# Regrouping the one-hot blocks, the position table and the token layout of the expert coefficient stage by pairs of tokens

A Trainium2 kernel in raw Bass, reviewed for correctness before it was run.

## The reference

~~~python
import numpy as np
import jax
import jax.numpy as jnp
def _softmax(x, axis=-1):
    return jax.nn.softmax(x, axis=axis)
def _gelu(x):
    return jax.nn.gelu(x, approximate=True)
def _silu(x):
    return jax.nn.silu(x)
def _sigmoid(x):
    return jax.nn.sigmoid(x)
def _layernorm(x, axis=-1, eps=1e-05):
    m = jnp.mean(x, axis=axis, keepdims=True)
    v = jnp.var(x, axis=axis, keepdims=True)
    return (x - m) / jnp.sqrt(v + eps)
def _scatter_add(tgt, idx, src, axis=0):
    return tgt.at[idx].add(src)
def _segment_sum(src, seg, n):
    return jax.ops.segment_sum(src, seg, n)
kernel_name = 'mk_xattn_ffn_d1_seqx_r4_768578'
def setup_inputs(seed: int=0):
    np.random.seed(seed)
    _w = jnp.asarray
    def _rec_inputs():
        import jax
        import jax.numpy as jnp
        _rk = jax.random.key(seed)
        x = -0.0002928 + 1 * jax.random.normal(jax.random.fold_in(_rk, 1), (4, 512, 256), jnp.float32)
        _lenS = 512 - jax.random.randint(jax.random.fold_in(_rk, 7), (4,), 0, max(1, 512 // 4) + 1, jnp.int32)
        _lenS2 = 512 - jax.random.randint(jax.random.fold_in(_rk, 8), (4,), 0, max(1, 512 // 4) + 1, jnp.int32)
        _ctx_1024P = jax.random.normal(jax.random.fold_in(_rk, 11), (4, 16, 256), jnp.float32)
        _ctx_1024c = jax.random.dirichlet(jax.random.fold_in(_rk, 511), 0.3 * jnp.ones((16,), jnp.float32), (4, 512))
        _ctx_1024t = jnp.einsum('bsk,bkd->bsd', _ctx_1024c, _ctx_1024P)
        _ctx_1024t = _ctx_1024t * jax.lax.rsqrt(jnp.mean(jnp.square(_ctx_1024t)) + 1e-12) * 0.953939
        ctx_1024 = -1.39393e-06 + 0.999914 * (_ctx_1024t + 0.3 * jax.random.normal(jax.random.fold_in(_rk, 611), (4, 512, 256), jnp.float32))
        return (x, ctx_1024)
    x, ctx_1024 = _rec_inputs()
    def _L0_xattn_setup():
        import jax, jax.numpy as jnp
        import numpy as np
        H = 16
        D_MODEL = 256
        D_K = D_MODEL // H
        def _split_heads(x, B, S):
            return x.reshape(B, S, H, D_K).transpose(0, 2, 1, 3)
        key = jax.random.key(seed)
        ks = jax.random.split(key, 11)
        B, S, D = (2, 512, D_MODEL)
        sc = 1.0 / np.sqrt(D)
        return {'query': jax.random.normal(ks[0], (B, S, D), jnp.float32), 'key': jax.random.normal(ks[1], (B, S, D), jnp.float32), 'value': jax.random.normal(ks[2], (B, S, D), jnp.float32), 'Wq': jax.random.normal(ks[3], (D, D), jnp.float32) * sc, 'bq': jnp.zeros((D,), jnp.float32), 'Wk': jax.random.normal(ks[4], (D, D), jnp.float32) * sc, 'bk': jnp.zeros((D,), jnp.float32), 'Wv': jax.random.normal(ks[5], (D, D), jnp.float32) * sc, 'bv': jnp.zeros((D,), jnp.float32), 'Wo': jax.random.normal(ks[6], (D, D), jnp.float32) * sc, 'bo': jnp.zeros((D,), jnp.float32)}
    _L0_xattn_all = _L0_xattn_setup()
    _L0_xattn_in = {k: v for k, v in _L0_xattn_all.items() if k in ('Wq', 'bq', 'Wk', 'bk', 'Wv', 'bv', 'Wo', 'bo')}
    del _L0_xattn_all
    def _L0_ffn_setup():
        import jax, jax.numpy as jnp
        import numpy as np
        EPS = 1e-05
        HEADS = 8
        DIM_KEY = 128
        K = 16
        NUM_KEYS = 64
        key = jax.random.key(seed)
        ks = jax.random.split(key, 5)
        B, T, D = (1, 256, 256)
        x = jax.random.normal(ks[0], (B, T, D), dtype=jnp.float32)
        norm_w = jnp.ones((D,), dtype=jnp.float32)
        wq = jax.random.normal(ks[1], (D, DIM_KEY * HEADS * 2), dtype=jnp.float32) * 0.02
        keys = jax.random.normal(ks[2], (HEADS, NUM_KEYS, 2, DIM_KEY), dtype=jnp.float32) * 0.02
        expert_down = jax.random.normal(ks[3], (NUM_KEYS * NUM_KEYS, D), dtype=jnp.float32) * 0.02
        expert_up = jax.random.normal(ks[4], (NUM_KEYS * NUM_KEYS, D), dtype=jnp.float32) * 0.02
        return {'x': x, 'norm_w': norm_w, 'wq': wq, 'keys': keys, 'expert_down': expert_down, 'expert_up': expert_up}
    _L0_ffn_all = _L0_ffn_setup()
    _L0_ffn_in = {k: v for k, v in _L0_ffn_all.items() if k in ('norm_w', 'wq', 'keys', 'expert_down', 'expert_up')}
    del _L0_ffn_all
    return {'x': x, 'ctx_1024': ctx_1024, 'L0_xattn_Wq': _L0_xattn_in['Wq'], 'L0_xattn_bq': _L0_xattn_in['bq'], 'L0_xattn_Wk': _L0_xattn_in['Wk'], 'L0_xattn_bk': _L0_xattn_in['bk'], 'L0_xattn_Wv': _L0_xattn_in['Wv'], 'L0_xattn_bv': _L0_xattn_in['bv'], 'L0_xattn_Wo': _L0_xattn_in['Wo'], 'L0_xattn_bo': _L0_xattn_in['bo'], 'L0_ffn_norm_w': _L0_ffn_in['norm_w'], 'L0_ffn_wq': _L0_ffn_in['wq'], 'L0_ffn_keys': _L0_ffn_in['keys'], 'L0_ffn_expert_down': _L0_ffn_in['expert_down'], 'L0_ffn_expert_up': _L0_ffn_in['expert_up']}
def reference(x, ctx_1024, L0_xattn_Wq, L0_xattn_bq, L0_xattn_Wk, L0_xattn_bk, L0_xattn_Wv, L0_xattn_bv, L0_xattn_Wo, L0_xattn_bo, L0_ffn_norm_w, L0_ffn_wq, L0_ffn_keys, L0_ffn_expert_down, L0_ffn_expert_up):
    import jax
    import jax.numpy as jnp
    def _L0_xattn_ref(query, key, value, Wq, bq, Wk, bk, Wv, bv, Wo, bo):
        import jax, jax.numpy as jnp
        import numpy as np
        H = 16
        D_MODEL = 256
        D_K = D_MODEL // H
        def _split_heads(x, B, S):
            return x.reshape(B, S, H, D_K).transpose(0, 2, 1, 3)
        B, S, D = query.shape
        q = _split_heads(query @ Wq + bq, B, S)
        k = _split_heads(key @ Wk + bk, B, key.shape[1])
        v = _split_heads(value @ Wv + bv, B, value.shape[1])
        scores = jnp.einsum('bhqd,bhkd->bhqk', q, k) / jnp.sqrt(jnp.asarray(D_K, q.dtype))
        p_attn = jax.nn.softmax(scores, axis=-1)
        x = jnp.einsum('bhqk,bhkd->bhqd', p_attn, v)
        x = x.transpose(0, 2, 1, 3).reshape(B, S, H * D_K)
        return x @ Wo + bo
    def _L0_ffn_ref(x, norm_w, wq, keys, expert_down, expert_up):
        import jax, jax.numpy as jnp
        import numpy as np
        EPS = 1e-05
        HEADS = 8
        DIM_KEY = 128
        K = 16
        NUM_KEYS = 64
        B, T, D = x.shape
        inv = jax.lax.rsqrt(jnp.mean(x * x, axis=-1, keepdims=True) + EPS)
        x_norm = x * inv * norm_w
        q = (x_norm @ wq).reshape(B, T, HEADS, 2, DIM_KEY)
        sim = jnp.einsum('bthpd,hkpd->pbthk', q, keys)
        s1, i1 = jax.lax.top_k(sim[0], K)
        s2, i2 = jax.lax.top_k(sim[1], K)
        all_idx = (i1[..., :, None] * NUM_KEYS + i2[..., None, :]).reshape(B, T, HEADS, K * K)
        all_scores = (s1[..., :, None] + s2[..., None, :]).reshape(B, T, HEADS, K * K)
        final_scores, pk = jax.lax.top_k(all_scores, K)
        final_idx = jnp.take_along_axis(all_idx, pk, axis=-1)
        wd = expert_down[final_idx]
        wu = expert_up[final_idx]
        hidden = jnp.einsum('btd,bthkd->bthk', x_norm, wd)
        hidden = jax.nn.gelu(hidden, approximate=False)
        hidden = hidden * jax.nn.relu(final_scores)
        out = jnp.einsum('bthk,bthkd->btd', hidden, wu)
        return out
    x = x + _L0_xattn_ref(_layernorm(x, axis=-1), ctx_1024, ctx_1024, L0_xattn_Wq, L0_xattn_bq, L0_xattn_Wk, L0_xattn_bk, L0_xattn_Wv, L0_xattn_bv, L0_xattn_Wo, L0_xattn_bo)
    x = x + _L0_ffn_ref(_layernorm(x, axis=-1), L0_ffn_norm_w, L0_ffn_wq, L0_ffn_keys, L0_ffn_expert_down, L0_ffn_expert_up)
    return x
_drawn_inputs = setup_inputs
def setup_inputs(seed=0):
    import zlib
    import numpy as np
    out = dict(_drawn_inputs(seed))
    spreads = {'L0_xattn_bq': (0.0, 0.382),
     'L0_xattn_bk': (0.0, 0.8),
     'L0_xattn_bv': (0.0, 0.1),
     'L0_xattn_bo': (0.0, 0.1),
     'L0_ffn_norm_w': (1.0, 0.6)}
    factors = {'L0_ffn_wq': 5.106,
     'L0_ffn_keys': 5.09,
     'L0_ffn_expert_down': 5.131,
     'L0_ffn_expert_up': 5.021}
    for name, (base, spread) in spreads.items():
        noise = np.random.default_rng([zlib.crc32(name.encode()), seed]).standard_normal(out[name].shape)
        drawn = base * np.exp(spread * noise) if base else spread * noise
        out[name] = jnp.asarray(drawn.astype(out[name].dtype))
    for name, factor in factors.items():
        out[name] = (out[name] * factor).astype(out[name].dtype)
    return out
~~~

## The kernel before

This version passed the check below.

Parts that the change does not touch are left out, as marked.

~~~python
import numpy as np
import concourse.bass as bass
from concourse import mybir
from contextlib import ExitStack
F32 = mybir.dt.float32
BF16 = mybir.dt.bfloat16
I32 = mybir.dt.int32
U32 = mybir.dt.uint32
ALU = mybir.AluOpType
ACT = mybir.ActivationFunctionType
AX = mybir.AxisListType
B, S, D = 4, 512, 256
NT = B * S
P = 128
KD = D // P
H, DK = 16, 16
HG = 4
NG = B * H // HG
TB = S // P
NSLOT = 6
QPART = (0, 0, 1, 1, 0, 2)
KPART = (0, 1, 0, 1, 2, 0)
SK = NSLOT * DK
MR = 2
EPS = 1e-5
FH, NK, TOPK = 8, 64, 16
NE = NK * NK
HP = FH * 2
JL = NE // P
TILES = NT // P
CH = 2
TC = CH * P
TK = 16
BPT = P // TK
ROWS = [TOPK // (a + 1) for a in range(TOPK)]
NC = sum(ROWS)
SEGS = []
for _a, _n in enumerate(ROWS):
    if SEGS and SEGS[-1][2] == _n:
        SEGS[-1] = (SEGS[-1][0], SEGS[-1][1] + 1, _n, SEGS[-1][3])
    else:
        SEGS.append((_a, 1, _n, sum(ROWS[:_a])))
GONE = float(np.float32(-3.0e38))
PBITS, LOW = 25, 6
class Arena:
    def __init__(self, tensor, words):
        self.tensor, self.words, self.at = tensor, words, 0
    def take(self, words, dt=F32):
# ... lines 49 to 51 left out
        v = self.tensor[:, a:a + words]
        return v if dt == F32 else v.bitcast(dt)
def build(nc, x, ctx_in, Wq, bq, Wk, bk, Wv, bv, Wo, bo, norm_w, wq, keys, down, up, out):
    ctx = ExitStack()
    with ctx:
        def sem(name):
            return ctx.enter_context(nc.semaphore(name))
        parts_d = nc.dram_tensor("parts_d", (B, 2, 3, D, S), BF16, kind="Internal").ap()
        mrow_d = nc.dram_tensor("mrow_d", (NG, MR * HG, S), BF16, kind="Internal").ap()
        x1_d = nc.dram_tensor("x1_d", (NT, D), F32, kind="Internal").ap()
        xn_d = nc.dram_tensor("xn_d", (P, KD, NT + P), F32, kind="Internal").ap()
        downT_d = nc.dram_tensor("downT_d", (P, KD, JL, P), F32, kind="Internal").ap()
        tok_d = nc.dram_tensor("tok_d", (TILES * P, 5 * P), BF16, kind="Internal").ap()
        WORDS = 53200
        mem = Arena(ctx.enter_context(nc.sbuf_tensor("mem", [P, WORDS], F32)), WORDS)
        psum = [ctx.enter_context(nc.psum_tensor(f"bank{i}", [P, 512], F32)) for i in range(8)]
# ... lines 68 to 72 left out
        s16 = mem.take(HP * TOPK).rearrange("p (h c n) -> p h c n", h=FH, c=2)
        i16 = mem.take(HP * TOPK, I32).rearrange("p (h c n) -> p h c n", h=FH, c=2)
        i64 = mem.take(FH * TOPK, I32).rearrange("p (h n) -> p h n", h=FH)
        gate = mem.take(2)
        one = mem.take(1)
        k64 = mem.take(1, I32)
        left = [mem.take(NK) for _ in range(2)]
        cand, c1, wkey, ikey = (mem.take(FH * NC).rearrange("p (h n) -> p h n", h=FH) for _ in range(4))
        cidx = mem.take(FH * NC, I32).rearrange("p (h n) -> p h n", h=FH)
        pcode = mem.take(FH * NC, I32).rearrange("p (h n) -> p h n", h=FH)
        best = mem.take(FH * 16).rearrange("p (h n) -> p h n", h=FH)
        kA, kB = (mem.take(FH * TOPK).rearrange("p (h n) -> p h n", h=FH) for _ in range(2))
        wA, wB, eH, eL = (mem.take(P, I32) for _ in range(4))
        wf = mem.take(P)
        wres = mem.take(P)
        tok = mem.take(5 * P // 2, BF16).rearrange("p (c n) -> p c n", c=5)
        tokS = mem.take(5 * P // 2, BF16).rearrange("p (c t) -> p c t", c=5)
        iota = mem.take(P * TK // 2, BF16).rearrange("p (c t) -> p c t", c=P)
        mark = mem.at
        x_sb = [mem.take(TB * D).rearrange("p (t d) -> p t d", t=TB) for _ in range(3)]
        c_sb = [mem.take(TB * D).rearrange("p (t d) -> p t d", t=TB) for _ in range(2)]
        xn_sb = mem.take(TB * D).rearrange("p (t d) -> p t d", t=TB)
        xT = mem.take(KD * S).rearrange("p (k t) -> p k t", k=KD)
        cT = mem.take(KD * S).rearrange("p (k t) -> p k t", k=KD)
        proj = [mem.take(S) for _ in range(2)]
        rest = mem.take(S)
        part = [mem.take(3 * S // 2, BF16).rearrange("p (c t) -> p c t", c=3) for _ in range(2)]
        qst = [mem.take(HG * S // 2, BF16).rearrange("p (h t) -> p h t", h=HG) for _ in range(4)]
        kst = [mem.take(HG * S // 2, BF16).rearrange("p (h t) -> p h t", h=HG) for _ in range(4)]
        v_sb = [mem.take(TB * H * 32).rearrange("p (t h c) -> p t h c", t=TB, h=H) for _ in range(2)]
        p_sb = [mem.take(HG * S).rearrange("p (h t) -> p h t", h=HG) for _ in range(3)]
        oT = [mem.take(S) for _ in range(2)]
        attn = mem.take(TB * D).rearrange("p (t d) -> p t d", t=TB)
# ... lines 106 to 127 left out
        chain = [mem.take(CH) for _ in range(6)]
        dn_sb = [mem.take(2 * D).rearrange("p (j d) -> p j d", j=2) for _ in range(2)]
        dT = [mem.take(KD * 2 * P).rearrange("p (k j e) -> p k j e", k=KD, j=2) for _ in range(2)]
        wq_sb = [mem.take(KD * 2 * P).rearrange("p (k n) -> p k n", k=KD) for _ in range(2)]
        ky_sb = [mem.take(2 * P).rearrange("p (c d) -> p c d", c=2) for _ in range(2)]
        wqT = mem.take(2 * KD * P).rearrange("p (c k f) -> p c k f", c=2, k=KD)
        kyT = mem.take(2 * NK).rearrange("p (c n) -> p c n", c=2)
        mem.at = mark
        downT = mem.take(KD * JL * P).rearrange("p (k j e) -> p k j e", k=KD, j=JL)
        up_sb = mem.take(JL * D).rearrange("p (j d) -> p j d", j=JL)
        coef = [mem.take(JL * TC).rearrange("p (j t) -> p j t", j=JL) for _ in range(2)]
        xm = [mem.take(KD * TC).rearrange("p (k t) -> p k t", k=KD) for _ in range(2)]
        oh = [mem.take(P * TK // 2, BF16).rearrange("p (c t) -> p c t", c=P) for _ in range(2)]
        oj = [mem.take(JL * TK // 2, BF16).rearrange("p (c t) -> p c t", c=JL) for _ in range(2)]
        ow = [mem.take(3 * JL * TK // 2, BF16).rearrange("p (w c t) -> p w c t", w=3, c=JL) for _ in range(2)]
        gm = [mem.take(2 * TC).rearrange("p (j t) -> p j t", j=2) for _ in range(4)]
        tokT = [mem.take(5 * P // 2, BF16).rearrange("p (c t) -> p c t", c=5) for _ in range(4)]
        outT = mem.take(KD * TC).rearrange("p (k t) -> p k t", k=KD)
        xr = mem.take(CH * D).rearrange("p (t d) -> p t d", t=CH)
        SLOTS = NG + 5
        NA = 6
        TASKS = ([("search", h) for h in range(FH)] + [("candidates", 0)] + [("choose", s) for s in range(4)] +
                 [("keys", 0)] + [("extract", s) for s in range(4)])
        def spread(n_tiles, first, steps):
            n = n_tiles * len(TASKS)
            return [(first + t * (steps - first) // n, t // len(TASKS), *TASKS[t % len(TASKS)]) for t in range(n)]
        def choice_start(tile):
            return 2 * HG + 2 * tile
        choice = {}
        for _t in range(NA):
# ... lines 158 to 162 left out
        for g in range(SLOTS):
# ... lines 164 to 179 left out
            if g % 2 == 0 and g >= choice_start(0):
# ... lines 181 to 183 left out
                if 1 <= tile <= NA:
                    ev.append((6, "tok", tile - 1))
            if g < JL // 2:
                ev.append((7, "down", g))
            if g < HP // 2:
# ... lines 189 to 193 left out
        def place(name, index):
            e = order[(name, index)]
            return e % 2, e // 2, psum[6 + e % 2]
        def wait_taken(eng, name, index):
            bank, n, _ = place(name, index)
# ... lines 199 to 234 left out
        HBN = 8
# ... lines 236 to 295 left out
        OWN = [q for q in range(16) if q % 3 != 0]
# ... lines 297 to 304 left out
        def at_least(eng, s, value):
            if isinstance(value, int) and value <= 0:
                return
            eng.wait_ge(s, value)
        class Steps:
            def __init__(self, eng, s):
                self.eng, self.s, self.n = eng, s, 0
            def count(self, instruction):
                instruction.then_inc(self.s, 1)
                self.n += 1
                return self.n
            def after(self, n):
                self.eng.wait_ge(self.s, n)
# ... lines 318 to 332 left out
        def on(k, lo, hi):
            return k is None or lo <= k <= hi
        FEW = 5
        def walk(k0, n_slots, t0, n_tiles, kk0):
            tasks = spread(n_tiles, 0, 16 * n_slots)
            if kk0 == -1:
                tasks = [(16 * n // FEW if n < FEW else 16 + 32 * (n - FEW) // (len(tasks) - FEW), *tasks[n][1:])
                         for n in range(len(tasks))]
            turned = t0 - 2 if kk0 in (None, 6) else t0 - 1
            for x in range(16 * n_slots):
                sl = x // 16
                kk = None if kk0 is None else kk0 + sl
                par = (0 if kk0 is None else kk0) + sl
                now = {"tasks": [(t0 + t, kind, i) for s, t, kind, i in tasks if s == x],
                       "fetch": [t0 + (t + 1) for s, t, kind, i in tasks if s == x and (kind, i) == ("search", 4)],
                       "mult": [(t0 + (t + 1), x - s) for s, t, kind, i in tasks
                                if x - s in (0, 1) and (kind, i) == ("choose", 3)],
                       "turn": [t0 + t for s, t, kind, i in tasks if s + 3 == x and (kind, i) == ("extract", 3)]}
                if x == 2 and kk0 in (None, 6):
                    now["turn"].insert(0, t0 - 1)
                if now["turn"]:
                    turned = now["turn"][-1]
                now["turned"] = turned
                yield x % 16, k0 + sl, par % 2, kk, now
        def back(k, par, kk, q, lag):
            q -= lag
            if q >= 0:
                return k, par, kk, q
            return k - 1, 1 - par, None if kk is None else kk - 1, q + 16
        block = ctx.enter_context(nc.Block())
        @block.sync
        def _(sp):
            for w, src in zip(w_sb, (Wq, Wk, Wv, Wo)):
                sp.dma_start(w, src.rearrange("(k p) n -> p k n", p=P)).then_inc(w_ld, 16)
            for n, src in enumerate((bq, bk)):
                for k in range(KD):
                    sp.dma_start(bqk[:, n, k:k + 1], src[k * P:(k + 1) * P].rearrange("(p o) -> p o", o=1)).then_inc(w_ld, 16)
            for k in range(KD):
                sp.dma_start(nw[:, k:k + 1], norm_w[k * P:(k + 1) * P].rearrange("(p o) -> p o", o=1)).then_inc(w_ld, 16)
            for n, src in enumerate((bv, bo)):
                sp.dma_start(brow[0:1, n * D:(n + 1) * D], src.rearrange("(o n) -> o n", o=1)).then_inc(w_ld, 16)
            def load_x(b):
# ... lines 375 to 399 left out
            def load_setup(n):
                if n < JL // 2:
                    if n >= 2:
                        wait_taken(sp, "down", n - 2)
                    src = down.rearrange("(p j) d -> p j d", j=JL)
                    sp.dma_start(dn_sb[n % 2], src[:, 2 * n:2 * n + 2, :]).then_inc(dn_ld[n % 2], 16)
                if n < HP // 2:
# ... lines 407 to 417 left out
                sp.dma_start(xn_d[:, :, rows], xnT[e]).then_inc(xn_wr[e], 16)
                if n == HBN - 1:
                    sp.dma_start(xn_d[:, :, NT:NT + P], xnT[e][:, :, TC - P:TC]).then_inc(xn_wr[e], 16)
            def load_sim_input(tile):
                if not isinstance(tile, int) or tile > 0:
                    sim_filled(sp, tile - 1)
                sp.dma_start(xs, xn_d[:, :, bass.ds(tile * P, P)]).then_inc(xs_ld, 16)
            def store_choice(tile):
                if isinstance(tile, int) and tile < NA:
                    wait_taken(sp, "tok", tile)
                else:
                    sp.wait_ge(tok_ev, tile - (NA - 1))
                sp.dma_start(tok_d[bass.ds(tile * P, P), :], tokS.rearrange("p c t -> p (c t)")).then_inc(tok_wr, 16)
            load_x(0)
            load_x(1)
            load_setup(0)
            load_setup(1)
            for n in range(4):
                store_parts(0, n)
            load_stacks(0)
            for g in range(SLOTS):
                b, r = g // HG, g % HG
                if 1 <= g <= NG:
                    relay_max(g - 1)
                if g + 1 < NG:
# ... lines 443 to 449 left out
                if r == 3 and b >= 1:
                    store_half(b - 1, 0)
                    store_half(b - 1, 1)
                if g < JL // 2:
                    wait_taken(sp, "down", g)
                    sp.dma_start(downT_d[:, :, 2 * g:2 * g + 2, :], dT[g % 2]).then_inc(dT_wr[g % 2], 16)
# ... lines 456 to 463 left out
                sp.wait_ge(s, 16 * B)
            sp.wait_ge(xn_wr[1], 16 * (B + 1))
            for s in dT_wr:
                sp.wait_ge(s, 16 * (JL // 4))
            sp.wait_ge(tok_wr, 16 * NA)
            sp.sem_inc(phase, 1)
            sp.wait_ge(phase, 5)
            def load_choice(tile, r):
                if isinstance(tile, int):
                    block_weighed(sp, (tile - 3) * BPT - 1)
                    block_weighed(sp, (tile - 3) * BPT - 2)
                sp.wait_ge(tok_wr, (tile + 1) * 16)
                sp.dma_start(tokT[r].rearrange("p c t -> p (c t)"), tok_d[bass.ds(tile * P, P), :]).then_inc(tokT_ld[r], 16)
            load_choice(0, 0)
            load_sim_input(NA)
            load_choice(1, 1)
            JQ = JL // 4
            for i in range(4):
                sp.dma_start(downT[:, :, i * JQ:(i + 1) * JQ, :], downT_d[:, :, i * JQ:(i + 1) * JQ, :]).then_inc(dt_ld[i], 16)
            for i in range(4):
                src = up.rearrange("(p j) d -> p j d", j=JL)[:, i * JQ:(i + 1) * JQ, :]
                sp.dma_start(up_sb[:, i * JQ:(i + 1) * JQ, :], src).then_inc(up_ld[i], 16)
            def run(*where):
                for q, k, par, kk, now in walk(*where):
                    if q == 0 and on(kk, 1, 8):
                        at_least(sp, out_wr, (k - 1) * 16)
                        sp.dma_start(xr, x1_d[bass.ds((k - 1) * TC, TC), :].rearrange("(t p) d -> p t d", p=P))\
                          .then_inc(xr_ld, 16)
                    if q == 2 and on(kk, -1, 6):
                        at_least(sp, g_mm, k * 16)
                        sp.dma_start(xm[1 - par], xn_d[:, :, bass.ds((k + 1) * TC, TC)]).then_inc(xm_ld[1 - par], 16)
                    for tile in now["turn"]:
                        store_choice(tile)
                    for tile in now["fetch"]:
                        load_sim_input(tile)
                    if q == 6 and on(kk, 1, 8):
                        sp.wait_ge(fin_add, k)
                        dst = out.rearrange("b s d -> (b s) d")[bass.ds((k - 1) * TC, TC), :]
                        sp.dma_start(dst.rearrange("(t p) d -> p t d", p=P), xr).then_inc(out_wr, 16)
                    if q == 6 and on(kk, 0, 6):
# ... lines 504 to 509 left out
        def _(pool):
# ... lines 511 to 515 left out
            nc.gpsimd.memset(one, 1.0).then_inc(econst, 1)
            nc.gpsimd.iota(pcode, pattern=[[0, FH], [1, NC]], base=8, channel_multiplier=0).then_inc(econst, 1)
            pool.wait_ge(consts, 3)
            nc.gpsimd.affine_select(out=identf, in_=identf, compare_op=ALU.not_equal, fill=1.0, base=0,
                                    pattern=[[-1, P]], channel_multiplier=1).then_inc(consts, 1)
            pool.wait_ge(consts, 4)
            nc.gpsimd.tensor_copy(identb, identf).then_inc(consts, 1)
# ... lines 523 to 529 left out
            def candidate_numbers(u):
# ... lines 531 to 539 left out
                for a, rows, n, at in SEGS:
# ... lines 541 to 543 left out
                    if rows == 1:
                        o, i0, i1 = o[:, :, 0, :], i0[:, :, 0, :], i1[:, :, 0, :]
                    steps.count(nc.gpsimd.tensor_tensor(o, i0, i1, ALU.add))
                steps.all()
                nc.gpsimd.tensor_tensor(cidx, cidx, pcode, ALU.add).then_inc(cix, 1)
            def weight_parts(v):
# ... lines 550 to 552 left out
                steps.all()
                n = steps.count(nc.gpsimd.tensor_tensor(c[:, 2, :], w, one.to_broadcast([P, P]), ALU.mult))
                steps.after(n)
                n = steps.count(nc.gpsimd.tensor_tensor(wres, w, c[:, 2, :], ALU.subtract))
# ... lines 557 to 578 left out
            def second_scale(n):
                a, r, v1, v2, v3, s2 = chain
                base = 6 * n
                pool.wait_ge(e_stat, 4 * (n + 1))
                if n:
                    pool.wait_ge(e_out, 2 * n)
                nc.gpsimd.tensor_scalar(a, mve[:, :, 1], EPS, None, ALU.add).then_inc(e_scale, 1)
                pool.wait_ge(e_scale, base + 1)
                nc.gpsimd.tensor_tensor(r, a, half[:, 0:CH], ALU.pow).then_inc(e_scale, 1)
                pool.wait_ge(e_scale, base + 2)
                nc.gpsimd.tensor_tensor(v1, mve[:, :, 1], r, ALU.mult).then_inc(e_scale, 1)
                pool.wait_ge(e_scale, base + 3)
                nc.gpsimd.tensor_tensor(v2, v1, r, ALU.mult).then_inc(e_scale, 1)
                pool.wait_ge(e_scale, base + 4)
                nc.gpsimd.tensor_scalar(v3, v2, EPS, None, ALU.add).then_inc(e_scale, 1)
                pool.wait_ge(e_scale, base + 5)
                nc.gpsimd.tensor_tensor(v2, v3, half[:, 0:CH], ALU.pow).then_inc(e_scale, 1)
                pool.wait_ge(e_scale, base + 6)
                nc.gpsimd.tensor_tensor(s2, v2, r, ALU.mult).then_inc(e_fin, 1)
            first_rstd(0)
            for n in (0, 2):
                split_projection(0, n)
            numbers = p_sb[2].rearrange("p h t -> p (h t)").bitcast(I32).rearrange("p (c t) -> p c t", c=P)
            nc.gpsimd.iota(numbers, pattern=[[1, P], [0, TK]], base=0, channel_multiplier=0).then_inc(iconst, 1)
            pool.wait_ge(iconst, 1)
            nc.gpsimd.tensor_copy(iota, numbers).then_inc(iconst, 1)
            for g in range(SLOTS):
                b, r = g // HG, g % HG
                tile = (g - choice_start(0)) // 2
                ends = g == choice_start(tile) + 1 and 0 <= tile < NA
                if r == 0 and b + 1 < B:
                    first_rstd(b + 1)
                if ends:
                    steps.restart()
                    candidate_numbers(tile)
                if r == 1 and b + 1 < B:
                    for n in range(4):
                        split_projection(b + 1, n)
                if r == 2 and b >= 1:
                    second_scale(2 * (b - 1))
                    second_scale(2 * (b - 1) + 1)
                if ends:
                    weight_parts(tile)
            pool.wait_ge(e_fin, 2 * B)
            pool.sem_inc(phase, 1)
            pool.wait_ge(phase, 5)
            def weigh(c, par, q):
                pool.wait_ge(oh_rdy, c * 2 + 2)
                at_least(pool, c_mm, c - 1)
                i0 = oj[q % 2].unsqueeze(1).to_broadcast([P, 3, JL, TK])
                t0 = q % BPT * TK
                i1 = tokT[2 * (1 - par) + q // BPT][:, 2:5, t0:t0 + TK].unsqueeze(2).to_broadcast([P, 3, JL, TK])
                nc.gpsimd.tensor_tensor(ow[q % 2], i0, i1, ALU.mult).then_inc(ow_rdy, 1)
            def run(*where):
                for q, k, par, kk, now in walk(*where):
                    for tile, kind, i in now["tasks"]:
                        if kind == "candidates":
                            candidate_numbers(tile)
                    if on(kk, -1, 6) and not (kk == -1 and q in OWN):
                        weigh((k + 1) * 16 + q, par, q)
                    for tile, kind, i in now["tasks"]:
                        if (kind, i) == ("extract", 3):
                            weight_parts(tile)
                steps.restart()
# ... lines 643 to 645 left out
        def _(act):
            act.wait_ge(w_ld, 12 * 16)
            def take(name, index):
                if name in ("o", "oT"):
                    return
                ps, done = wait_filled(act, name, index)
                if name in ("xT", "cT"):
                    b, e = index
                    dst = xT if name == "xT" else cT
                    src = ps[:, :].rearrange("p (k t) -> p k t", k=KD)
                    nc.scalar.copy(dst[:, :, e * TC:(e + 1) * TC], src).then_inc(done, 1)
                elif name == "proj":
                    b, n = index
# ... lines 659 to 662 left out
                elif name == "v":
# ... lines 664 to 669 left out
                    for t in range(CH):
                        i = nc.scalar.copy(v_sb[b % 2][:, e * CH + t, :, 0:DK], src[:, t])
                    i.then_inc(done, 1)
                elif name == "max":
                    if index >= 2:
                        act.wait_ge(mr_wr[index % 2], 16 * (index // 2))
                    nc.scalar.copy(mrow[index % 2][0:MR * HG, :], ps[0:MR * HG, 0:S // 2].bitcast(BF16)).then_inc(done, 1)
                elif name == "aT":
                    b, e = index
                    src = ps[:, :].rearrange("p (k t) -> p k t", k=KD)
                    nc.scalar.copy(aT[:, :, e * TC:(e + 1) * TC], src).then_inc(done, 1)
                elif name == "yT":
                    b, e = index
# ... lines 683 to 688 left out
                elif name == "down":
                    src = ps[:, :].rearrange("p (k j e) -> p k j e", k=KD, j=2)
                    if index >= 2:
                        act.wait_ge(dT_wr[index % 2], 16 * (index // 2))
                    nc.scalar.copy(dT[index % 2], src).then_inc(done, 1)
                elif name == "sim":
                    tile, n = index
                    if tile and n == 0:
                        act.wait_ge(st1, FH * tile)
                    nc.scalar.copy(sim[:, n * 512:(n + 1) * 512], ps[:, :]).then_inc(done, 1)
                elif name == "tok":
                    if index:
                        act.wait_ge(tok_wr, 16 * index)
                    nc.scalar.copy(tokS, ps[:, 0:5 * P // 2].bitcast(BF16).rearrange("p (c t) -> p c t", c=5))\
                      .then_inc(done, 1)
                elif name == "wqT":
                    if index >= 1:
                        wait_taken(act, "wqk", index - 1)
                    nc.scalar.copy(wqT, ps[:, :].rearrange("p (c k f) -> p c k f", c=2, k=KD)).then_inc(done, 1)
                elif name == "kyT":
                    nc.scalar.copy(kyT, ps[:, 0:2 * NK].rearrange("p (c n) -> p c n", c=2)).then_inc(done, 1)
                elif name == "wqk":
                    src = ps[:, 0:KD * 2 * NK].rearrange("p (k n) -> p k n", k=KD)
                    nc.scalar.copy(wqk[:, :, index * 2 * NK:(index + 1) * 2 * NK], src).then_inc(done, 1)
                else:
                    raise ValueError(name)
            def probabilities(g, i):
# ... lines 716 to 720 left out
                if quad == 2 and hh == 0:
                    act.wait_ge(iconst, 2)
                nc.scalar.activation(p_sb[quad % 3][:, hh, :], psum[3 + n % 2][:, :], ACT.Exp, scale=DK ** -0.5)\
                  .then_inc(p_ready, 1)
            for _, name, index in before:
                take(name, index)
            for g in range(SLOTS):
                for i in range(16):
                    if 2 <= g < NG + 2:
                        probabilities(g - 2, i)
                    if i == 2 and 3 <= g < NG + 3:
                        act.wait_ge(pv_done, 4 * (g - 2))
                        if g >= 5:
                            bank, n, _ = place("oT", g - 5)
                            act.wait_ge(misc_full[bank], n + 1)
                        nc.scalar.copy(oT[(g - 3) % 2], psum[5][:, :]).then_inc(o_ev, 1)
                    for _, name, index in [e for e in plan[g] if e[0] == i]:
                        take(name, index)
            wait_taken(act, "yT", (B - 1, 1))
            act.sem_inc(phase, 1)
            act.wait_ge(phase, 5)
            def take_sim(tile, n):
                act.wait_ge(sim_mm, tile * 2 - (2 * NA - 1 - n))
                if n == 0:
                    at_least(act, st1, tile * FH)
                nc.scalar.copy(sim[:, n * 512:(n + 1) * 512], psum[0][:, :]).then_inc(sim_ev, 1)
            def take_tok(tile):
                tok_filled(act, tile)
                act.wait_ge(tok_wr, tile * 16)
                nc.scalar.copy(tokS, psum[1][:, 0:5 * P // 2].bitcast(BF16).rearrange("p (c t) -> p c t", c=5))\
                  .then_inc(tok_ev, 1)
            def gelu(g, q):
                act.wait_ge(g_mm, g + 1)
                at_least(act, o_mm, g - 3)
                nc.scalar.activation(gm[q % 4], psum[4 + q % 2][:, :].rearrange("p (j t) -> p j t", j=2), ACT.Gelu)\
                  .then_inc(g_act, 1)
            def take_coef(k, par, q):
                act.wait_ge(c_mm, (k + 1) * 16 + (q + 1))
                if q == 0:
                    at_least(act, m_rdy, k * 16)
                src = psum[2 + q % 2][:, :].rearrange("p (t j) -> p j t", j=JL)
                nc.scalar.copy(coef[1 - par][:, :, q * TK:(q + 1) * TK], src).then_inc(c_ev, 1)
            def take_out(k):
                act.wait_ge(o_mm, k * 16)
                for c in range(KD):
                    i = nc.scalar.copy(outT[:, c, :], psum[6 + c][:, 0:TC])
                i.then_inc(ot_ev, 1)
            take_sim(NA, 0)
# ... lines 769 to 784 left out
        def _(dve):
# ... lines 786 to 976 left out
            for g in range(SLOTS):
                b, r = g // HG, g % HG
                for i in range(16):
                    if i == 0 and 1 <= g <= NG:
                        max_parts(g - 1)
                    if g < NG:
                        n = 16 * g + i
                        dve.wait_ge(s_full, n + 1)
                        nc.vector.tensor_reduce(nmx[g % 2][:, i % TB, i // TB:i // TB + 1], psum[n % 3][:, :], AX.X,
                                                ALU.max, negate=True).then_inc(s_max, 1)
                    if i == 3 and r == 0 and b + 1 < B:
# ... lines 988 to 999 left out
                        choose_experts(tile, kind, n)
            dve.wait_ge(e_out, 4 * B)
            dve.sem_inc(phase, 1)
            dve.wait_ge(phase, 5)
            def one_hots(k, par, kk, q):
                c, r = (k + 1) * 16 + q, 2 * (1 - par) + q // BPT
                if kk == -1 and q == 0:
                    dve.wait_ge(iconst, 2)
                if q % BPT == 0:
                    dve.wait_ge(tokT_ld[r], ((k + 1) * 2 + q // BPT) * 4 + (16 - 4 * r))
                at_least(dve, c_mm, c - 1)
                block_weighed(dve, c - 2)
                t0 = q % BPT * TK
                tt = tokT[r]
                nc.vector.tensor_tensor(oj[q % 2], tt[:, 1:2, t0:t0 + TK].to_broadcast([P, JL, TK]), iota[:, 0:JL, :],
                                        ALU.is_equal).then_inc(oh_rdy, 1)
                nc.vector.tensor_tensor(oh[q % 2], tt[:, 0:1, t0:t0 + TK].to_broadcast([P, P, TK]), iota,
                                        ALU.is_equal).then_inc(oh_rdy, 1)
                if kk == -1 and q in OWN:
                    dve.wait_ge(oh_rdy, c * 2 + 1)
                    i0 = oj[q % 2].unsqueeze(1).to_broadcast([P, 3, JL, TK])
                    i1 = tt[:, 2:5, t0:t0 + TK].unsqueeze(2).to_broadcast([P, 3, JL, TK])
                    nc.vector.tensor_tensor(ow[q % 2], i0, i1, ALU.mult).then_inc(ow_own, 1)
            def weigh_hidden(k, par, q):
                dve.wait_ge(g_act, k * 16 + (q + 1))
                if q == 0:
                    dve.wait_ge(c_ev, (k + 1) * 16)
                nc.vector.tensor_tensor(gm[q % 4], gm[q % 4], coef[par][:, 2 * q:2 * q + 2, :], ALU.mult)\
                  .then_inc(m_rdy, 1)
            def add_residual(k):
                dve.wait_ge(fin_mm, k)
                dve.wait_ge(xr_ld, k * 16)
                nc.vector.tensor_tensor(xr, psum[1][:, :].rearrange("p (t d) -> p t d", t=CH), xr, ALU.add)\
                  .then_inc(fin_add, 1)
            def run(*where):
# ... lines 1035 to 1048 left out
        def _(pe):
            def mm(o, l, r, first=True, last=True):
                return nc.tensor.matmul(o, l, r, start=first, stop=last)
            def turn(o, i, ident):
                return nc.tensor.transpose(o, i, ident)
            def event(name, index):
                bank, n, ps = place(name, index)
# ... lines 1056 to 1068 left out
                elif name == "proj":
# ... lines 1070 to 1073 left out
                    for k in range(KD):
                        last = mm(ps[:, :], w[:, k, n4 // 2 * P:(n4 // 2 + 1) * P], src[:, k, :], k == 0, k == KD - 1)
                elif name == "v":
                    b, e = index
# ... lines 1078 to 1155 left out
            def scores(g, i):
# ... lines 1157 to 1161 left out
                hh, t = i // TB, i % TB
                mm(psum[n % 3][:, :], qst[g % 4][0:SK, hh, t * P:(t + 1) * P], kst[g % 4][0:SK, hh, :]).then_inc(s_full, 1)
            def turned_scores(g, i):
                n = 16 * g + i
# ... lines 1166 to 1172 left out
            def values(quad):
# ... lines 1174 to 1181 left out
                for hh in range(HG):
                    last = mm(psum[5][32 * hh:32 * hh + 32, :], v_sb[b % 2][:, t, r * HG + hh, :], p_sb[quad % 3][:, hh, :],
                              t == 0, t == TB - 1)
                last.then_inc(pv_done, 1)
# ... lines 1186 to 1203 left out
            def similarities(tile, n):
# ... lines 1205 to 1207 left out
                for k in range(KD):
                    last = mm(psum[0][:, :], xs[:, k, :], wqk[:, k, n * 512:(n + 1) * 512], k == 0, k == KD - 1)
                last.then_inc(sim_mm, 1)
            def turn_numbers(tile, k, q):
# ... lines 1212 to 1214 left out
                at_least(pe, fin_add, k - 1 if q <= 3 else k)
                psb = psum[1][:, 0:5 * P // 2].bitcast(BF16)
                for c in range(5):
                    last = turn(psb[:, c * P:(c + 1) * P], tok[:, c, :], identb)
                last.then_inc(tok_mm, 1)
            def coefficients(k, q):
                c = (k + 1) * 16 + q
                pe.wait_ge(oh_rdy, c * 2 + 2)
                block_weighed(pe, c)
                at_least(pe, c_ev, c - 1)
                for t in range(TK):
                    for w in range(3):
                        last = mm(psum[2 + q % 2][:, t * JL:(t + 1) * JL], oh[q % 2][:, :, t], ow[q % 2][:, w, :, t],
                                  w == 0, w == 2)
                last.then_inc(c_mm, 1)
            def hidden(k, kk, par, q):
                if kk == 0 and q % 4 == 0:
                    pe.wait_ge(dt_ld[q // 4], 16)
                if q == 0:
                    pe.wait_ge(xm_ld[par], (k - par) * 8 + 16)
                at_least(pe, g_act, k * 16 + (q - 1))
                for j in range(2):
                    for c in range(KD):
                        last = mm(psum[4 + q % 2][:, j * TC:(j + 1) * TC], downT[:, c, 2 * q + j, :], xm[par][:, c, :],
                                  c == 0, c == KD - 1)
                last.then_inc(g_mm, 1)
            def output(k, kk, q):
# ... lines 1242 to 1246 left out
                for j in range(2):
                    for c in range(KD):
                        last = mm(psum[6 + c][:, 0:TC], up_sb[:, 2 * q + j, c * P:(c + 1) * P], gm[q % 4][:, j, :],
                                  q == 0 and j == 0, q == 15 and j == 1)
                last.then_inc(o_mm, 1)
            def turn_output(k, turned):
# ... lines 1253 to 1255 left out
                for t in range(CH):
                    for c in range(KD):
                        last = turn(psum[1][:, t * D + c * P:t * D + (c + 1) * P], outT[:, c, t * P:(t + 1) * P], identf)
                last.then_inc(fin_mm, 1)
            similarities(NA, 0)
# ... lines 1261 to 1278 left out
_INS = ["x", "ctx_1024", "L0_xattn_Wq", "L0_xattn_bq", "L0_xattn_Wk", "L0_xattn_bk", "L0_xattn_Wv", "L0_xattn_bv",
        "L0_xattn_Wo", "L0_xattn_bo", "L0_ffn_norm_w", "L0_ffn_wq", "L0_ffn_keys", "L0_ffn_expert_down",
        "L0_ffn_expert_up"]
def kernel(**inputs):
# ... lines 1283 to 1286 left out
    for name in _INS:
        a = np.ascontiguousarray(inputs[name])
        arrays[f"in_{name}"] = a
        args.append(nc.dram_tensor(f"in_{name}", a.shape, mybir.dt.from_np(a.dtype), kind="ExternalInput").ap())
    out = nc.dram_tensor("out_0", (B, S, D), F32, kind="ExternalOutput").ap()
# ... lines 1292 to 1295 left out
~~~

## The change

The coefficient stage builds bf16 one-hot blocks for 16 tokens and multiplies them on TensorE one token at a time, so each matmul reads its operands with a stride of 16 elements. The change stores the blocks as eight groups of two tokens. A token's operand is then read with a stride of two, while VectorE still writes unit-step pairs. The position table shrinks to two copies of each number and is broadcast over the groups. The transposed choices are stored block by block, so that a block's three weight rows are adjacent and the weighing operands need few dimensions.

~~~diff
--- before.py
+++ after.py
@@ -31,8 +31,10 @@
 CH = 2
 TC = CH * P
 TK = 16
 BPT = P // TK
+PAIR = 2
+TP = TK // PAIR
 ROWS = [TOPK // (a + 1) for a in range(TOPK)]
 NC = sum(ROWS)
 SEGS = []
 for _a, _n in enumerate(ROWS):
@@ -85,10 +87,10 @@
         wA, wB, eH, eL = (mem.take(P, I32) for _ in range(4))
         wf = mem.take(P)
         wres = mem.take(P)
         tok = mem.take(5 * P // 2, BF16).rearrange("p (c n) -> p c n", c=5)
-        tokS = mem.take(5 * P // 2, BF16).rearrange("p (c t) -> p c t", c=5)
-        iota = mem.take(P * TK // 2, BF16).rearrange("p (c t) -> p c t", c=P)
+        tokS = mem.take(5 * P // 2, BF16).rearrange("p (b c t) -> p b c t", b=BPT, c=5)
+        iota = mem.take(P * PAIR // 2, BF16).rearrange("p (c t) -> p c t", c=P)
         mark = mem.at
         x_sb = [mem.take(TB * D).rearrange("p (t d) -> p t d", t=TB) for _ in range(3)]
         c_sb = [mem.take(TB * D).rearrange("p (t d) -> p t d", t=TB) for _ in range(2)]
         xn_sb = mem.take(TB * D).rearrange("p (t d) -> p t d", t=TB)
@@ -136,13 +138,14 @@
         downT = mem.take(KD * JL * P).rearrange("p (k j e) -> p k j e", k=KD, j=JL)
         up_sb = mem.take(JL * D).rearrange("p (j d) -> p j d", j=JL)
         coef = [mem.take(JL * TC).rearrange("p (j t) -> p j t", j=JL) for _ in range(2)]
         xm = [mem.take(KD * TC).rearrange("p (k t) -> p k t", k=KD) for _ in range(2)]
-        oh = [mem.take(P * TK // 2, BF16).rearrange("p (c t) -> p c t", c=P) for _ in range(2)]
-        oj = [mem.take(JL * TK // 2, BF16).rearrange("p (c t) -> p c t", c=JL) for _ in range(2)]
-        ow = [mem.take(3 * JL * TK // 2, BF16).rearrange("p (w c t) -> p w c t", w=3, c=JL) for _ in range(2)]
+        oh = [mem.take(P * TK // 2, BF16).rearrange("p (a c t) -> p a c t", a=TP, c=P) for _ in range(2)]
+        oj = [mem.take(JL * TK // 2, BF16).rearrange("p (a c t) -> p a c t", a=TP, c=JL) for _ in range(2)]
+        ow = [mem.take(3 * JL * TK // 2, BF16).rearrange("p (w a c t) -> p w a c t", w=3, a=TP, c=JL)
+              for _ in range(2)]
         gm = [mem.take(2 * TC).rearrange("p (j t) -> p j t", j=2) for _ in range(4)]
-        tokT = [mem.take(5 * P // 2, BF16).rearrange("p (c t) -> p c t", c=5) for _ in range(4)]
+        tokT = [mem.take(5 * P // 2, BF16).rearrange("p (b c t) -> p b c t", b=BPT, c=5) for _ in range(4)]
         outT = mem.take(KD * TC).rearrange("p (k t) -> p k t", k=KD)
         xr = mem.take(CH * D).rearrange("p (t d) -> p t d", t=CH)
         SLOTS = NG + 5
         NA = 6
@@ -358,8 +361,12 @@
             q -= lag
             if q >= 0:
                 return k, par, kk, q
             return k - 1, 1 - par, None if kk is None else kk - 1, q + 16
+        def weighing(q, tt):
+            i0 = oj[q % 2].unsqueeze(1).to_broadcast([P, 3, TP, JL, PAIR])
+            w = tt[:, q % BPT, 2:5, :].rearrange("p w (a t) -> p w a t", a=TP)
+            return i0, w.unsqueeze(3).to_broadcast([P, 3, TP, JL, PAIR])
         block = ctx.enter_context(nc.Block())
         @block.sync
         def _(sp):
             for w, src in zip(w_sb, (Wq, Wk, Wv, Wo)):
@@ -426,9 +433,9 @@
                 if isinstance(tile, int) and tile < NA:
                     wait_taken(sp, "tok", tile)
                 else:
                     sp.wait_ge(tok_ev, tile - (NA - 1))
-                sp.dma_start(tok_d[bass.ds(tile * P, P), :], tokS.rearrange("p c t -> p (c t)")).then_inc(tok_wr, 16)
+                sp.dma_start(tok_d[bass.ds(tile * P, P), :], tokS.rearrange("p b c t -> p (b c t)")).then_inc(tok_wr, 16)
             load_x(0)
             load_x(1)
             load_setup(0)
             load_setup(1)
@@ -472,9 +479,9 @@
                 if isinstance(tile, int):
                     block_weighed(sp, (tile - 3) * BPT - 1)
                     block_weighed(sp, (tile - 3) * BPT - 2)
                 sp.wait_ge(tok_wr, (tile + 1) * 16)
-                sp.dma_start(tokT[r].rearrange("p c t -> p (c t)"), tok_d[bass.ds(tile * P, P), :]).then_inc(tokT_ld[r], 16)
+                sp.dma_start(tokT[r].rearrange("p b c t -> p (b c t)"), tok_d[bass.ds(tile * P, P), :]).then_inc(tokT_ld[r], 16)
             load_choice(0, 0)
             load_sim_input(NA)
             load_choice(1, 1)
             JQ = JL // 4
@@ -597,10 +604,10 @@
                 nc.gpsimd.tensor_tensor(s2, v2, r, ALU.mult).then_inc(e_fin, 1)
             first_rstd(0)
             for n in (0, 2):
                 split_projection(0, n)
-            numbers = p_sb[2].rearrange("p h t -> p (h t)").bitcast(I32).rearrange("p (c t) -> p c t", c=P)
-            nc.gpsimd.iota(numbers, pattern=[[1, P], [0, TK]], base=0, channel_multiplier=0).then_inc(iconst, 1)
+            numbers = p_sb[2].rearrange("p h t -> p (h t)")[:, 0:P * PAIR].bitcast(I32).rearrange("p (c t) -> p c t", c=P)
+            nc.gpsimd.iota(numbers, pattern=[[1, P], [0, PAIR]], base=0, channel_multiplier=0).then_inc(iconst, 1)
             pool.wait_ge(iconst, 1)
             nc.gpsimd.tensor_copy(iota, numbers).then_inc(iconst, 1)
             for g in range(SLOTS):
                 b, r = g // HG, g % HG
@@ -624,11 +631,9 @@
             pool.wait_ge(phase, 5)
             def weigh(c, par, q):
                 pool.wait_ge(oh_rdy, c * 2 + 2)
                 at_least(pool, c_mm, c - 1)
-                i0 = oj[q % 2].unsqueeze(1).to_broadcast([P, 3, JL, TK])
-                t0 = q % BPT * TK
-                i1 = tokT[2 * (1 - par) + q // BPT][:, 2:5, t0:t0 + TK].unsqueeze(2).to_broadcast([P, 3, JL, TK])
+                i0, i1 = weighing(q, tokT[2 * (1 - par) + q // BPT])
                 nc.gpsimd.tensor_tensor(ow[q % 2], i0, i1, ALU.mult).then_inc(ow_rdy, 1)
             def run(*where):
                 for q, k, par, kk, now in walk(*where):
                     for tile, kind, i in now["tasks"]:
@@ -698,9 +703,9 @@
                     nc.scalar.copy(sim[:, n * 512:(n + 1) * 512], ps[:, :]).then_inc(done, 1)
                 elif name == "tok":
                     if index:
                         act.wait_ge(tok_wr, 16 * index)
-                    nc.scalar.copy(tokS, ps[:, 0:5 * P // 2].bitcast(BF16).rearrange("p (c t) -> p c t", c=5))\
+                    nc.scalar.copy(tokS, ps[:, 0:5 * P // 2].bitcast(BF16).rearrange("p (c b t) -> p b c t", c=5, b=BPT))\
                       .then_inc(done, 1)
                 elif name == "wqT":
                     if index >= 1:
                         wait_taken(act, "wqk", index - 1)
@@ -746,9 +751,9 @@
                 nc.scalar.copy(sim[:, n * 512:(n + 1) * 512], psum[0][:, :]).then_inc(sim_ev, 1)
             def take_tok(tile):
                 tok_filled(act, tile)
                 act.wait_ge(tok_wr, tile * 16)
-                nc.scalar.copy(tokS, psum[1][:, 0:5 * P // 2].bitcast(BF16).rearrange("p (c t) -> p c t", c=5))\
+                nc.scalar.copy(tokS, psum[1][:, 0:5 * P // 2].bitcast(BF16).rearrange("p (c b t) -> p b c t", c=5, b=BPT))\
                   .then_inc(tok_ev, 1)
             def gelu(g, q):
                 act.wait_ge(g_mm, g + 1)
                 at_least(act, o_mm, g - 3)
@@ -1008,18 +1013,19 @@
                 if q % BPT == 0:
                     dve.wait_ge(tokT_ld[r], ((k + 1) * 2 + q // BPT) * 4 + (16 - 4 * r))
                 at_least(dve, c_mm, c - 1)
                 block_weighed(dve, c - 2)
-                t0 = q % BPT * TK
                 tt = tokT[r]
-                nc.vector.tensor_tensor(oj[q % 2], tt[:, 1:2, t0:t0 + TK].to_broadcast([P, JL, TK]), iota[:, 0:JL, :],
+                high, low = (tt[:, q % BPT, c, :].rearrange("p (a t) -> p a t", a=TP).unsqueeze(2) for c in range(2))
+                nc.vector.tensor_tensor(oj[q % 2], low.to_broadcast([P, TP, JL, PAIR]),
+                                        iota[:, 0:JL, :].unsqueeze(1).to_broadcast([P, TP, JL, PAIR]),
                                         ALU.is_equal).then_inc(oh_rdy, 1)
-                nc.vector.tensor_tensor(oh[q % 2], tt[:, 0:1, t0:t0 + TK].to_broadcast([P, P, TK]), iota,
+                nc.vector.tensor_tensor(oh[q % 2], high.to_broadcast([P, TP, P, PAIR]),
+                                        iota.unsqueeze(1).to_broadcast([P, TP, P, PAIR]),
                                         ALU.is_equal).then_inc(oh_rdy, 1)
                 if kk == -1 and q in OWN:
                     dve.wait_ge(oh_rdy, c * 2 + 1)
-                    i0 = oj[q % 2].unsqueeze(1).to_broadcast([P, 3, JL, TK])
-                    i1 = tt[:, 2:5, t0:t0 + TK].unsqueeze(2).to_broadcast([P, 3, JL, TK])
+                    i0, i1 = weighing(q, tt)
                     nc.vector.tensor_tensor(ow[q % 2], i0, i1, ALU.mult).then_inc(ow_own, 1)
             def weigh_hidden(k, par, q):
                 dve.wait_ge(g_act, k * 16 + (q + 1))
                 if q == 0:
@@ -1223,9 +1229,10 @@
                 block_weighed(pe, c)
                 at_least(pe, c_ev, c - 1)
                 for t in range(TK):
                     for w in range(3):
-                        last = mm(psum[2 + q % 2][:, t * JL:(t + 1) * JL], oh[q % 2][:, :, t], ow[q % 2][:, w, :, t],
+                        a, e = t // PAIR, t % PAIR
+                        last = mm(psum[2 + q % 2][:, t * JL:(t + 1) * JL], oh[q % 2][:, a, :, e], ow[q % 2][:, w, a, :, e],
                                   w == 0, w == 2)
                 last.then_inc(c_mm, 1)
             def hidden(k, kk, par, q):
                 if kk == 0 and q % 4 == 0:
~~~

## The check

The check is the build for the chip, then a run in the instruction-level simulator with its race detector on. The run must end, and the outputs must be finite and agree with the reference within bounds. The ways it can end:

A. it passes
B. a data race: two accesses to the same memory (SBUF, PSUM or DRAM) that nothing orders, a PSUM bank conflict among them
C. a semaphore race: a wait that different increments can meet, or an increment or clear that is not ordered with a wait and can change what the wait sees
D. deadlock or hang: instructions wait on each other for ever, whether the build finds the cycle, the simulator stops, or the run times out
E. NaN or inf turns up in an output or on the way
F. wrong values: finite, but they differ from the reference by more than the check allows
G. a read of memory that was never written or still holds another tile's data, or an access out of bounds
H. the build refuses the kernel: no space, an operand or instruction that the hardware rules do not allow, or a check of the builder such as low-precision accumulation
I. the chip stops the program with an error

## The review, before the run

**Layout of the choices.** PE still writes `psb[:, c * P:(c + 1) * P]`, so PSUM holds (c, token). Both ACT copies view it as `"p (c b t) -> p b c t", c=5, b=BPT`. That source has free steps 16, 128, 1 and counts 8, 5, 16, and the output is a contiguous run of 640. `tokS` and `tokT` share this layout. Both DMAs flatten it as `"p b c t -> p (b c t)"`, so the DRAM round trip preserves it. No reader of the old order remains in the shown code. The left-out lines could hold one only if the author had missed it.

**Indices.** The old block start was `q % BPT * TK`, and the new index `tt[:, q % BPT, c, :]` names the same 16 tokens. `high` is row 0 and feeds `oh`; `low` is row 1 and feeds `oj`, as before. The generator's `c` has its own scope, so the block number `c` used in the later waits survives. PE reads `a, e = t // PAIR, t % PAIR`, which matches the `(a t)` split with a=8. The matmul operands keep their shapes, [128,128] and [128,32], with a step of 2 elements.

**Position table.** It takes `P * PAIR // 2` = 128 words, or 256 bf16 values, viewed as [128, 2]. The staging view takes 256 of the 2048 words of `p_sb[2]`. The pattern `[[1, P], [0, PAIR]]` fills all of it with 0 to 127, exact in bf16. ACT's first use of that buffer still waits for `iconst` 2, and so does DVE's first one-hot. No unwritten element is read.

**Space.** The arena shrinks by 896 words. Everything from `mark` on shifts equally in both overlays, and the five-way `phase` wait still separates them. `oh`, `oj` and `ow` keep their sizes.

**Ordering.** No wait or increment is altered.
- `oj` and `oh`: DVE waits on `c_mm` and `block_weighed(dve, c - 2)` before rewriting a slot. PE waits for `oh_rdy` at `c * 2 + 2`.
- `ow`: Pool waits for `oh_rdy` at `c * 2 + 2` and `c_mm` at `c - 1`, so block c-2 has been consumed. DVE's own share waits for `oh_rdy` at `c * 2 + 1`, which covers `oj`.
- `tokS`: ACT still waits for `tok_wr` before overwriting it.
- `tokT`: loads wait on `tok_wr`, and those whose tile is a Python int also go through `block_weighed`; DVE waits on `tokT_ld`, and Pool reads behind DVE's `oh_rdy`.
- Coefficient banks 2 and 3: same outputs, same `c_ev` gate.

**Place of least trust: operand rank.** `weighing` gives two operands of logical shape [P, 3, 8, 32, 2], and the output `ow` is a third, which is four free dimensions each. The Trainium skill's page "DVE: scalar operands, raw-bit mode, write accounting and state across instructions" describes the tensor-tensor form as three 3-D patterns. The real steps have to be worked out:
- `i0` has steps 0, 64, 2, 1. The last three dimensions are contiguous, so it folds to [3 step 0][512 step 1].
- `i1` has steps 16, 2, 0, 1. Since 16 = 8 × 2, w and a fold to [24 step 2][32 step 0][2 step 1], exactly three.
- The output `ow` is one run of 1536.

The (b, c, t) order makes that middle fold possible. Under the old (c, t) order the w step would be 128 and four dimensions would remain. The risk left is a builder that counts dimensions before folding, or one that wants all three operands to keep a common split. The one-hot compares need only three free dimensions: `high` has steps 2, 0, 1, and `iota` has steps 0, 2, 1.

**Numerics.** The same bf16 values are compared and multiplied, and each token's three products accumulate in the same order. The results should be identical.

All DVE operands start at partition 0, Pool touches no PSUM, and every bf16 start is element-aligned.

Chances: A 0.80, B 0.03, C 0.01, D 0.01, E 0.01, F 0.03, G 0.01, H 0.09, I 0.01.

Forecast: A

## The result

The version passed the check. It also gave the right result on a Trainium2 chip.

## Which parts matter

Each of these was run through the same check:

- the change without its part at lines 430 to 476 (from `sp.dma_start(tok_d[bass.ds(tile * P, P), :], tokS.rearrange("p c t -> `) of the kernel before: was refused by the build ("ValueError: Input dims and shape must have the same length. input_dims = [["p"], ["c"], ["t"]], input_shape = [128, 8, 5, 16] /   line 1299, in kernel: build(nc, *args, out) /   line 370, in build: @block.sync")
- the change without its part at lines 601 to 630 (from `numbers = p_sb[2].rearrange("p h t -> p (h t)").bitcast(I32).rearrange`) of the kernel before: was refused by the build ("AssertionError: tensor_copy free size mismatch: AP[0] has 256 elements per partition, AP[1] has 2048 elements per partition /   line 1301, in kernel: build(nc, *args, out) /   line 516, in build: @block.gpsimd")
- the change without its part at lines 702 to 750 (from `nc.scalar.copy(tokS, ps[:, 0:5 * P // 2].bitcast(BF16).rearrange("p (c`) of the kernel before: gave wrong values ("output 0 (4, 512, 256): relative error 4.906e+00 (under 2e-2 is asked for); farthest at (3, 261, 1): -2633.42919921875 for -14.435382843017578")

## Why

**The reordered layout is applied at every end.** PE still writes `psb[:, c * P:(c + 1) * P]`, so PSUM holds (row, token). Both ACT copies now view it as `"p (c b t) -> p b c t", c=5, b=BPT`, and both DMAs flatten with `"p b c t -> p (b c t)"`. `tt[:, q % BPT, c, :]` then names the 16 tokens that `t0:t0 + TK` named before.

The run without the ACT part decides how fragile this is. The old view has shape [128, 5, 128] and `tokS` has [128, 8, 5, 16]. Both hold 640 elements, the build accepted the copy, and the output had a relative error of 4.906.

Worked out, block 0's weight rows `2:5` would then hold positions 32 to 79 of row 0, the high numbers of tokens 32 to 79. Whole numbers up to 127 in place of weights fit an output of -2633 against -14, though no intermediate was printed. That run reverted both copies together, so it does not show what either does alone.

**The DMA views are guarded by rank.** Without the part at lines 430 to 476 the build refused with "Input dims and shape must have the same length". The old three-name string left on either four-dimensional view fails that length test; a wrong order among four names was not run.

**The position table and its staging shrink together.** `iota` holds 128 × 2 bf16 values, and `[:, 0:P * PAIR]` cuts the staging view to the same 256. Without that part the build stopped on "AP[0] has 256 elements per partition, AP[1] has 2048 elements per partition". The left-out range also covers Pool's `weigh`, but the build stopped first, so that run says nothing of `weigh`. Reuse of `p_sb[2]` is still ordered by `act.wait_ge(iconst, 2)` before quad 2, and DVE's first one-hot waits for the same count.

**Writer and reader of the blocks agree.** DVE, and Pool for most blocks of `ow`, write group a, number c, token e of the pair. PE reads `oh[q % 2][:, a, :, e]` and `ow[q % 2][:, w, a, :, e]` with `a, e = t // PAIR, t % PAIR`, the same split as `"p (a t) -> p a t", a=TP`. Using `a, e = t % TP, t // TP` instead would stay in bounds but pick another token's column for every t except 0 and 15, so it should give wrong values without an error (not run).

**The weighing operands fit.** `weighing` asks for four free dimensions. In `tt` the row step is 16 = 8 × 2, so rows and groups merge into 24 steps of 2, followed by 32 of step 0 and 2 of step 1. `oj` reduces to 3 × 512 and `ow` to one run of 1536. With the old (row, token) order the row step would be 128 and this merge would be lost; whether the build would refuse that was not run.

**Ordering is inherited.** The diff changes no wait or increment. `oh`, `oj` and `ow` keep two buffers of unchanged size, guarded by `at_least(dve, c_mm, c - 1)`, `block_weighed(dve, c - 2)` and `pe.wait_ge(oh_rdy, c * 2 + 2)`. The words taken from the arena fall by 1024 - 128 = 896; its size, `WORDS`, is unchanged.

**Not settled.** The evidence does not show whether the builder merges dimensions as worked out or accepts the rank in another way. No run isolates the PE indices, the `weighing` helper or the new one-hot operands. No timing is shown.

## On a chip

The version gave the right result on a Trainium2 chip, so the layout and operand forms hold there for the inputs run. Whether the smaller stride saves time is not shown: the Trainium skill's page "SBUF — State Buffer" charges accesses that cross 16-byte lines, and the code cuts the PE operand step from 32 bytes to 4, but no duration was printed.

## The review in hindsight

The forecast of A was right. The deciding step was following the reordered choices from PSUM through both ACT copies, both DMAs and the readers shown, instead of checking only the rewritten compares. "Both ACT copies view it as `"p (c b t) -> p b c t", c=5, b=BPT`" names the part whose absence gave finite wrong values in a run, so the check fell on a place that mattered.

The other decisive step was the arithmetic on `weighing`: "Since 16 = 8 × 2, w and a fold to [24 step 2][32 step 0][2 step 1]". It gave a concrete reason why the operand could be accepted, and the 0.09 on H matched the doubt that remained. The pass shows the operands were accepted, but not that they were folded this way.

The review named operand rank as the place of least trust. Of the parts tested by omission, the one that broke silently was the ACT copy, where the shapes differ and only the element count agrees. The review checked that line and found it right, but did not say that a slip there would get past the build.

## What to carry to other kernels

When a buffer's layout is reordered, list every writer, DMA flattening and reader, and follow one element through all of them. Do not count on the build to catch a missed one: here a stale DMA view and a stale table size were refused, but a stale view in the ScalarE copy, with the same number of elements, built and gave finite wrong numbers. Where an operand gains logical dimensions, write out its real steps and merge those that run on from each other before judging whether it fits.
